# Per-unit stage timetables for the post-scan phase, with the last unit's output stages split into two half-width passes that borrow scan buffers

A Trainium2 kernel in Tile, reviewed for correctness before it was run.

## The reference

~~~python
import numpy as np
import jax
import jax.numpy as jnp
def _softmax(x, axis=-1):
    return jax.nn.softmax(x, axis=axis)
def _gelu(x):
    return jax.nn.gelu(x, approximate=True)
def _silu(x):
    return jax.nn.silu(x)
def _sigmoid(x):
    return jax.nn.sigmoid(x)
def _layernorm(x, axis=-1, eps=1e-05):
    m = jnp.mean(x, axis=axis, keepdims=True)
    v = jnp.var(x, axis=axis, keepdims=True)
    return (x - m) / jnp.sqrt(v + eps)
def _scatter_add(tgt, idx, src, axis=0):
    return tgt.at[idx].add(src)
def _segment_sum(src, seg, n):
    return jax.ops.segment_sum(src, seg, n)
kernel_name = 'mk_seq_preln_d1_jaxref_r8_28c167'
def setup_inputs(seed: int=0):
    np.random.seed(seed)
    _w = jnp.asarray
    def _L0_attn_setup():
        import jax, jax.numpy as jnp
        import numpy as np
        D_MODEL = 256
        D_INNER = 256
        D_XB = 64
        D_STATE = 32
        DT_RANK = 128
        D_FF = 704
        BATCH = 2
        SEQ = 128
        EPS = 1e-05
        def _rmsnorm(x, w):
            var = jnp.mean(jnp.square(x), axis=-1, keepdims=True)
            return x * jax.lax.rsqrt(var + EPS) * w
        def _selective_scan(x, dt, A, B, C):
            b, l, g, p = x.shape
            n = A.shape[-1]
            def step(h, inp):
                x_t, dt_t, B_t, C_t = inp
                dA = jnp.exp(dt_t[..., None] * A)
                h = dA * h + (dt_t * x_t)[..., None] * B_t[:, :, None, :]
                y = jnp.einsum('bgpn,bgn->bgp', h, C_t)
                return (h, y)
            h0 = jnp.zeros((b, g, p, n), x.dtype)
            xs = tuple((jnp.moveaxis(a, 1, 0) for a in (x, dt, B, C)))
            _, ys = jax.lax.scan(step, h0, xs)
            return jnp.moveaxis(ys, 0, 1)
        def _mamba(u, in_proj_w, dt_proj_w, dt_proj_b, A_log, D_param, out_proj_w):
            b, l, _ = u.shape
            zxbcdt = u @ in_proj_w.T
            splits = np.cumsum([D_INNER, D_XB, D_XB, D_INNER]).tolist()
            z, x, Bc, Cc, dt_raw = jnp.split(zxbcdt, splits, axis=-1)
            dt = jax.nn.softplus(dt_raw @ dt_proj_w.T + dt_proj_b)
            g = D_INNER // D_STATE
            g_kv = D_XB // D_STATE
            rep = g // g_kv
            x = jnp.repeat(x.reshape(b, l, g_kv, D_STATE), rep, axis=2)
            Bm = jnp.repeat(Bc.reshape(b, l, g_kv, D_STATE), rep, axis=2)
            Cm = Cc.reshape(b, l, g, D_STATE)
            A = -jnp.exp(A_log).reshape(g, D_STATE, D_STATE)
            dt = dt.reshape(b, l, g, D_STATE)
            y = _selective_scan(x, dt, A, Bm, Cm).reshape(b, l, D_INNER)
            y = y + x.reshape(b, l, D_INNER) * D_param
            y = y * jax.nn.silu(z)
            return y @ out_proj_w.T
        def _forward(hidden_states, in_proj_w, dt_proj_w, dt_proj_b, A_log, D_param, out_proj_w, gate_w, up_w, down_w, norm1_w, norm2_w):
            h = hidden_states + _mamba(_rmsnorm(hidden_states, norm1_w), in_proj_w, dt_proj_w, dt_proj_b, A_log, D_param, out_proj_w)
            xn = _rmsnorm(h, norm2_w)
            mlp = jax.nn.silu(xn @ gate_w.T) * (xn @ up_w.T) @ down_w.T
            return h + mlp
        key = jax.random.key(seed)
        ks = jax.random.split(key, 8)
        s = lambda k, shape, scale=0.02: jax.random.normal(k, shape, jnp.float32) * scale
        proj_dim = 2 * D_INNER + 2 * D_XB + DT_RANK
        return {'hidden_states': jax.random.normal(ks[0], (BATCH, SEQ, D_MODEL), jnp.float32), 'in_proj_w': s(ks[1], (proj_dim, D_MODEL)), 'dt_proj_w': s(ks[2], (D_INNER, DT_RANK)), 'dt_proj_b': jnp.full((D_INNER,), -4.6, jnp.float32), 'A_log': jnp.log(jnp.tile(jnp.arange(1, D_STATE + 1, dtype=jnp.float32), (D_INNER, 1))), 'D_param': jnp.ones((D_INNER,), jnp.float32), 'out_proj_w': s(ks[3], (D_MODEL, D_INNER)), 'gate_w': s(ks[4], (D_FF, D_MODEL)), 'up_w': s(ks[5], (D_FF, D_MODEL)), 'down_w': s(ks[6], (D_MODEL, D_FF)), 'norm1_w': jnp.ones((D_MODEL,), jnp.float32), 'norm2_w': jnp.ones((D_MODEL,), jnp.float32)}
    _L0_attn_in = _L0_attn_setup()
    def _L0_ffn_setup():
        import jax, jax.numpy as jnp
        import numpy as np
        B, S, D, H = (4, 256, 256, 1024)
        def fwht(x):
            orig_shape = x.shape
            n = orig_shape[-1]
            x = x.reshape(-1, n)
            h = 1
            while h < n:
                xb = x.reshape(-1, n // (2 * h), 2, h)
                a = xb[:, :, 0, :]
                b = xb[:, :, 1, :]
                x = jnp.stack([a + b, a - b], axis=2).reshape(-1, n)
                h *= 2
            scale = jnp.asarray(1.0 / np.sqrt(n), dtype=x.dtype)
            return (x * scale).reshape(orig_shape)
        key = jax.random.key(seed)
        kx, k1, k2, k3 = jax.random.split(key, 4)
        x = jax.random.normal(kx, (B, S, D), dtype=jnp.float32)
        W1 = jax.random.normal(k1, (H, D), dtype=jnp.float32) * (1.0 / np.sqrt(D))
        W2 = jax.random.normal(k2, (D, H), dtype=jnp.float32) * (1.0 / np.sqrt(H))
        W3 = jax.random.normal(k3, (H, D), dtype=jnp.float32) * (1.0 / np.sqrt(D))
        return {'x': x, 'W1': W1, 'W2': W2, 'W3': W3}
    _L0_ffn_in = _L0_ffn_setup()
    _d = {'L0_attn_hidden_states': _L0_attn_in['hidden_states'], 'L0_attn_in_proj_w': _L0_attn_in['in_proj_w'], 'L0_attn_dt_proj_w': _L0_attn_in['dt_proj_w'], 'L0_attn_dt_proj_b': _L0_attn_in['dt_proj_b'], 'L0_attn_A_log': _L0_attn_in['A_log'], 'L0_attn_D_param': _L0_attn_in['D_param'], 'L0_attn_out_proj_w': _L0_attn_in['out_proj_w'], 'L0_attn_gate_w': _L0_attn_in['gate_w'], 'L0_attn_up_w': _L0_attn_in['up_w'], 'L0_attn_down_w': _L0_attn_in['down_w'], 'L0_attn_norm1_w': _L0_attn_in['norm1_w'], 'L0_attn_norm2_w': _L0_attn_in['norm2_w'], 'L0_ffn_W1': _L0_ffn_in['W1'], 'L0_ffn_W2': _L0_ffn_in['W2'], 'L0_ffn_W3': _L0_ffn_in['W3']}
    _x0 = _d['L0_attn_hidden_states']
    _d['L0_attn_hidden_states'] = jax.random.normal(jax.random.fold_in(jax.random.key(seed), 1), (4, 1024, 256), dtype=_x0.dtype)
    del _x0
    return _d
def reference(L0_attn_hidden_states, L0_attn_in_proj_w, L0_attn_dt_proj_w, L0_attn_dt_proj_b, L0_attn_A_log, L0_attn_D_param, L0_attn_out_proj_w, L0_attn_gate_w, L0_attn_up_w, L0_attn_down_w, L0_attn_norm1_w, L0_attn_norm2_w, L0_ffn_W1, L0_ffn_W2, L0_ffn_W3):
    def _L0_attn_ref(hidden_states, in_proj_w, dt_proj_w, dt_proj_b, A_log, D_param, out_proj_w, gate_w, up_w, down_w, norm1_w, norm2_w):
        import jax, jax.numpy as jnp
        import numpy as np
        D_MODEL = 256
        D_INNER = 256
        D_XB = 64
        D_STATE = 32
        DT_RANK = 128
        D_FF = 704
        BATCH = 2
        SEQ = 128
        EPS = 1e-05
        def _rmsnorm(x, w):
            var = jnp.mean(jnp.square(x), axis=-1, keepdims=True)
            return x * jax.lax.rsqrt(var + EPS) * w
        def _selective_scan(x, dt, A, B, C):
            b, l, g, p = x.shape
            n = A.shape[-1]
            def step(h, inp):
                x_t, dt_t, B_t, C_t = inp
                dA = jnp.exp(dt_t[..., None] * A)
                h = dA * h + (dt_t * x_t)[..., None] * B_t[:, :, None, :]
                y = jnp.einsum('bgpn,bgn->bgp', h, C_t)
                return (h, y)
            h0 = jnp.zeros((b, g, p, n), x.dtype)
            xs = tuple((jnp.moveaxis(a, 1, 0) for a in (x, dt, B, C)))
            _, ys = jax.lax.scan(step, h0, xs)
            return jnp.moveaxis(ys, 0, 1)
        def _mamba(u, in_proj_w, dt_proj_w, dt_proj_b, A_log, D_param, out_proj_w):
            b, l, _ = u.shape
            zxbcdt = u @ in_proj_w.T
            splits = np.cumsum([D_INNER, D_XB, D_XB, D_INNER]).tolist()
            z, x, Bc, Cc, dt_raw = jnp.split(zxbcdt, splits, axis=-1)
            dt = jax.nn.softplus(dt_raw @ dt_proj_w.T + dt_proj_b)
            g = D_INNER // D_STATE
            g_kv = D_XB // D_STATE
            rep = g // g_kv
            x = jnp.repeat(x.reshape(b, l, g_kv, D_STATE), rep, axis=2)
            Bm = jnp.repeat(Bc.reshape(b, l, g_kv, D_STATE), rep, axis=2)
            Cm = Cc.reshape(b, l, g, D_STATE)
            A = -jnp.exp(A_log).reshape(g, D_STATE, D_STATE)
            dt = dt.reshape(b, l, g, D_STATE)
            y = _selective_scan(x, dt, A, Bm, Cm).reshape(b, l, D_INNER)
            y = y + x.reshape(b, l, D_INNER) * D_param
            y = y * jax.nn.silu(z)
            return y @ out_proj_w.T
        def _forward(hidden_states, in_proj_w, dt_proj_w, dt_proj_b, A_log, D_param, out_proj_w, gate_w, up_w, down_w, norm1_w, norm2_w):
            h = hidden_states + _mamba(_rmsnorm(hidden_states, norm1_w), in_proj_w, dt_proj_w, dt_proj_b, A_log, D_param, out_proj_w)
            xn = _rmsnorm(h, norm2_w)
            mlp = jax.nn.silu(xn @ gate_w.T) * (xn @ up_w.T) @ down_w.T
            return h + mlp
        return _forward(hidden_states, in_proj_w, dt_proj_w, dt_proj_b, A_log, D_param, out_proj_w, gate_w, up_w, down_w, norm1_w, norm2_w)
    def _L0_ffn_ref(x, W1, W2, W3):
        import jax, jax.numpy as jnp
        import numpy as np
        B, S, D, H = (4, 256, 256, 1024)
        def fwht(x):
            orig_shape = x.shape
            n = orig_shape[-1]
            x = x.reshape(-1, n)
            h = 1
            while h < n:
                xb = x.reshape(-1, n // (2 * h), 2, h)
                a = xb[:, :, 0, :]
                b = xb[:, :, 1, :]
                x = jnp.stack([a + b, a - b], axis=2).reshape(-1, n)
                h *= 2
            scale = jnp.asarray(1.0 / np.sqrt(n), dtype=x.dtype)
            return (x * scale).reshape(orig_shape)
        up_gate = jnp.einsum('bsd,hd->bsh', x, W1)
        up_lin = jnp.einsum('bsd,hd->bsh', x, W3)
        hidden = jax.nn.silu(up_gate) * up_lin
        hidden = fwht(hidden)
        out = jnp.einsum('bsh,dh->bsd', hidden, W2)
        return out
    x = L0_attn_hidden_states
    x = x + _L0_attn_ref(_layernorm(x, axis=-1), L0_attn_in_proj_w, L0_attn_dt_proj_w, L0_attn_dt_proj_b, L0_attn_A_log, L0_attn_D_param, L0_attn_out_proj_w, L0_attn_gate_w, L0_attn_up_w, L0_attn_down_w, L0_attn_norm1_w, L0_attn_norm2_w)
    x = x + _L0_ffn_ref(_layernorm(x, axis=-1), L0_ffn_W1, L0_ffn_W2, L0_ffn_W3)
    return x
_drawn_inputs = setup_inputs
def setup_inputs(seed=0):
    import zlib
    import numpy as np
    out = dict(_drawn_inputs(seed))
    spreads = {'L0_attn_dt_proj_b': (-4.599999904632568, 0.6),
     'L0_attn_D_param': (1.0, 0.6),
     'L0_attn_norm1_w': (1.0, 0.6),
     'L0_attn_norm2_w': (1.0, 0.6)}
    factors = {'L0_attn_in_proj_w': 5.19,
     'L0_attn_dt_proj_w': 8.0,
     'L0_attn_A_log': 8.0,
     'L0_attn_out_proj_w': 4.884,
     'L0_attn_gate_w': 21.813,
     'L0_attn_up_w': 19.537,
     'L0_attn_down_w': 19.649,
     'L0_ffn_W1': 8.0,
     'L0_ffn_W2': 8.0,
     'L0_ffn_W3': 8.0}
    for name, (base, spread) in spreads.items():
        noise = np.random.default_rng([zlib.crc32(name.encode()), seed]).standard_normal(out[name].shape)
        drawn = base * np.exp(spread * noise) if base else spread * noise
        out[name] = jnp.asarray(drawn.astype(out[name].dtype))
    for name, factor in factors.items():
        out[name] = (out[name] * factor).astype(out[name].dtype)
    return out
~~~

## The kernel before

This version passed the check below.

~~~python
from collections import defaultdict
from contextlib import ExitStack
from functools import partial
import concourse.bass as bass
import concourse.tile as tile
from concourse import mybir
from concourse._compat import with_exitstack
F32 = mybir.dt.float32
AF = mybir.ActivationFunctionType
ALU = mybir.AluOpType
PSUM = bass.MemoryType.PSUM
DRAM = bass.MemoryType.DRAM
P = 128
BATCH, SEQ, DM = 4, 1024, 256
DFF = 704
HID = 1024
T = 512
TT = T // P
EPS = 1e-5
CZ, CXB, CC, CDT = 0, 256, 384, 640
@with_exitstack
def tile_block(ctx: ExitStack, tc: tile.TileContext, a, out):
    nc = tc.nc
    wp = ctx.enter_context(tc.tile_pool(name="w", bufs=1))
    p1 = ctx.enter_context(tc.tile_pool(name="p1", bufs=1))
    p2 = ctx.enter_context(tc.tile_pool(name="p2", bufs=2))
    p3 = ctx.enter_context(tc.tile_pool(name="p3", bufs=3))
    pda = ctx.enter_context(tc.tile_pool(name="pda", bufs=4))
    sm = ctx.enter_context(tc.tile_pool(name="sm", bufs=4))
    dr = ctx.enter_context(tc.tile_pool(name="dr", bufs=2, space=DRAM))
    ps_b = ctx.enter_context(tc.tile_pool(name="ps_b", bufs=1, space=PSUM))
    ps_x = ctx.enter_context(tc.tile_pool(name="ps_x", bufs=1, space=PSUM))
    ps_y = ctx.enter_context(tc.tile_pool(name="ps_y", bufs=1, space=PSUM))
    ps_m = ctx.enter_context(tc.tile_pool(name="ps_m", bufs=4, space=PSUM))
    ctx.enter_context(tc.manual_schedule())
    def dense_psum():
        return ps_m.tile([P, T], F32, tag="dense", name="dense")
    def load(name, shape, src, dtype=F32):
        t = wp.tile(shape, dtype, tag=name, name=name)
        nc.sync.dma_start(out=t, in_=src)
        return t
    def load_x(u):
        u["x"] = p3.tile([P, TT, DM], F32, tag="x", name="x")
        b, c = u["b"], u["c"]
        nc.sync.dma_start(
            out=u["x"], in_=a["x"][b, c * T : (c + 1) * T, :].rearrange("(t p) d -> p t d", p=P)
        )
    us = [{"b": b, "c": c} for b in range(BATCH) for c in range(SEQ // T)]
    load_x(us[0])
    ident = load("ident", [P, P], a["ident"])
    n1 = load("n1", [P, 2], a["n1"])
    win = load("win", [P, 2, 768], a["win"].rearrange("(k p) f -> p k f", p=P))
    dtw = load("dtw", [P, DM], a["dtw"])
    dtb = load("dtb", [P, 2], a["dtb"])
    nega = load("nega", [P, 64], a["alog"])
    n2 = load("n2", [P, 2], a["n2"])
    dpar = load("dpar", [P, 2], a["dpar"])
    rsel = load("rsel", [P, 8, 32], a["rsel"])
    mhalf = wp.tile([P, TT], F32, tag="mhalf", name="mhalf")
    nc.vector.memset(mhalf, -0.5)
    w2h = wp.tile([P, 8, DM], F32, tag="w2h", name="w2h")
    W = {}
    def load_weights():
        W["wo"] = load("wo", [P, 2, DM], a["wo"].rearrange("(k p) f -> p k f", p=P))
        W["wg"] = load("wg", [P, 2, DFF], a["wg"].rearrange("(k p) f -> p k f", p=P))
        W["wu"] = load("wu", [P, 2, DFF], a["wu"].rearrange("(k p) f -> p k f", p=P))
        wd = W["wd"] = wp.tile([P, 6, DM], F32, tag="wd", name="wd")
        nc.sync.dma_start(
            out=wd[:, 0:5, :], in_=a["wd"][0:640, :].rearrange("(k p) f -> p k f", p=P)
        )
        nc.sync.dma_start(out=wd[0:64, 5, :], in_=a["wd"][640:DFF, :])
        W["had"] = load("had", [P, P], a["had"])
        big = W["big"] = p1.tile([P, 8, T], F32, tag="big", name="w2big")
        nc.sync.dma_start(out=big[:, :, 0:DM], in_=a["w2"].rearrange("(k p) f -> p k f", p=P))
    def load_weights2():
        W["w1"] = load("w1", [P, 2, HID], a["w1"].rearrange("(k p) f -> p k f", p=P))
        W["w3"] = load("w3", [P, 2, HID], a["w3"].rearrange("(k p) f -> p k f", p=P))
    load_x(us[1])
    def scale_win():
        for k in range(2):
            nc.vector.tensor_scalar(win[:, k, :], win[:, k, :], n1[:, k : k + 1], None, ALU.mult)
    def scale_weights():
        wo, wg, wu = (W[n] for n in ("wo", "wg", "wu"))
        nc.vector.tensor_scalar(wo, wo, 0.5, None, ALU.mult)
        for k in range(2):
            nc.vector.tensor_scalar(wg[:, k, :], wg[:, k, :], n2[:, k : k + 1], None, ALU.mult)
            nc.vector.tensor_scalar(wu[:, k, :], wu[:, k, :], n2[:, k : k + 1], None, ALU.mult)
    def hadamard(step):
        big = W["big"]
        src, dst = big[:, :, 0:DM], big[:, :, DM:T]
        if step % 2:
            src, dst = dst, src
        h = 1 << step
        for lo in range(8):
            if lo & h:
                continue
            nc.gpsimd.tensor_tensor(dst[:, lo, :], src[:, lo, :], src[:, lo + h, :], ALU.add)
            nc.gpsimd.tensor_tensor(dst[:, lo + h, :], src[:, lo, :], src[:, lo + h, :], ALU.subtract)
    def hadamard_end(k):
        pw = dense_psum().rearrange("p (k d) -> p k d", k=2)
        for j in range(2):
            nc.tensor.matmul(
                pw[:, j, :], lhsT=W["had"], rhs=W["big"][:, k + j, DM:T], start=True, stop=True
            )
        nc.scalar.mul(w2h[:, k : k + 2, :], pw, 1.0 / 32.0)
    def row_stats(u, src, ts, centred=True):
        if 0 in ts:
            u["mv"] = sm.tile([P, 2, TT], F32, tag="mv", name="mv")
        for t in ts:
            junk = p1.tile([P, DM], F32, tag="junk", name="junk")
            nm, ms = u["mv"][:, 0, t : t + 1], u["mv"][:, 1, t : t + 1]
            if centred:
                nc.scalar.activation(
                    junk, src[:, t, :], AF.Identity, scale=-1.0 / (16 * DM), accum_out=nm
                )
            nc.scalar.activation(
                junk,
                src[:, t, :],
                AF.Square,
                bias=nm if centred else 0.0,
                scale=1.0 / 16,
                accum_out=ms,
            )
    def rsqrt_eps(dst, var):
        nc.gpsimd.tensor_scalar(dst, var, EPS, 1.0, ALU.add, ALU.mult)
        nc.gpsimd.tensor_tensor(dst, dst, mhalf, ALU.pow)
    def scaled_rows(dst, src, scale, bias, ts):
        for t in ts:
            nc.scalar.activation(
                dst[:, t, :],
                src[:, t, :],
                AF.Identity,
                bias=bias[:, t : t + 1] if bias is not None else 0.0,
                scale=scale[:, t : t + 1],
            )
    def transposes(u, src):
        u["pt"] = [dense_psum() for _ in range(2)]
        for k in range(2):
            for t in range(TT):
                nc.tensor.transpose(
                    u["pt"][k][:, t * P : (t + 1) * P], src[:, t, k * P : (k + 1) * P], ident
                )
    def transposed(u, name):
        u[name] = p3.tile([P, 2, T], F32, tag="T", name=name)
        for k in range(2):
            nc.scalar.copy(u[name][:, k, :], u["pt"][k])
    def project(w, col, n, src):
        dst = dense_psum()
        for k in range(2):
            nc.tensor.matmul(
                dst[:n],
                lhsT=w[:, k, col : col + n],
                rhs=src[:, k, :],
                start=(k == 0),
                stop=(k == 1),
            )
        return dst
    todo = defaultdict(lambda: defaultdict(list))
    def at(tick, lane, fn, *args):
        todo[tick][lane].append(partial(fn, *args))
    def run(tick, lane):
        for fn in todo[tick].pop(lane, ()):
            fn()
    def gated(tick, u, dst, wa, wb, chunks, src):
        g = [{} for _ in chunks]
        def pe(i, name, w):
            c, n = chunks[i]
            g[i][name] = project(W[w], c * P, n, u[src])
        def silus():
            for i, (_, n) in enumerate(chunks):
                g[i]["si"] = p3.tile([P, T], F32, tag="si", name="si")
                nc.scalar.activation(g[i]["si"][:n], g[i]["pg"][:n], AF.Silu)
        def up(i):
            n = chunks[i][1]
            g[i]["up"] = p3.tile([P, T], F32, tag="up", name="up")
            nc.scalar.copy(g[i]["up"][:n], g[i]["pu"][:n])
        def product(i):
            c, n = chunks[i]
            nc.gpsimd.tensor_tensor(u[dst][:n, c, :], g[i]["si"][:n], g[i]["up"][:n], ALU.mult)
        three = len(chunks) == 3
        steps = [(i, *s) for s in (("pg", wa), ("pu", wb)) for i in range(len(chunks))]
        for k, step in enumerate(steps):
            at(tick + k // 2, "PE", pe, *step)
        at(tick + 1, "ACTend" if three else "ACT", silus)
        at(tick + 2, "ACT", up, 0)
        for i in range(1, len(chunks)):
            at(tick + 2, "ACTend", up, i)
        at(tick + 2, "POOL", product, 0)
        for i in range(1, len(chunks)):
            at(tick + 3, "POOL", product, i)
    def add_rows(tick, u, lhs, rhs, per_tick, lane="PE"):
        po = {}
        def pe(t):
            if t % 2 == 0:
                po[t // 2] = dense_psum().rearrange("p (t d) -> p t d", t=2)
            left, right = lhs(), rhs()
            n = len(left)
            for k in range(n):
                nc.tensor.matmul(
                    po[t // 2][:, t % 2, :],
                    lhsT=left[k][:, t * P : (t + 1) * P],
                    rhs=right[k],
                    start=(k == 0),
                    stop=(k == n - 1),
                )
        def add(i):
            hr = u["hr"][:, 2 * i : 2 * i + 2, :]
            nc.vector.tensor_tensor(hr, hr, po[i], ALU.add)
        for t in range(TT):
            at(tick + t // per_tick, lane, pe, t)
            if t % 2:
                at(tick + t // per_tick + 1, "DVE", add, t // 2)
    def pre(u, H):
        s = {}
        def small():
            s["small"] = t = sm.tile([P, 4, TT], F32, tag="s", name="s")
            rr, nmr = t[:, 0, :], t[:, 1, :]
            nc.gpsimd.tensor_scalar(rr, u["mv"][:, 1, :], 1.0 + EPS, EPS * EPS, ALU.mult, ALU.add)
            nc.gpsimd.tensor_tensor(rr, rr, mhalf, ALU.pow)
            nc.gpsimd.tensor_tensor(nmr, u["mv"][:, 0, :], rr, ALU.mult)
            nc.gpsimd.tensor_scalar(nmr, nmr, 16.0, None, ALU.mult)
            s["rr"], s["nmr"] = rr, nmr
        def small_end():
            r1, nm1 = (s["small"][:, i, :] for i in (2, 3))
            rsqrt_eps(r1, u["mv"][:, 1, :])
            nc.gpsimd.tensor_tensor(nm1, u["mv"][:, 0, :], r1, ALU.mult)
            nc.gpsimd.tensor_scalar(nm1, nm1, 16.0, None, ALU.mult)
            u["r1"], u["nm1"] = r1, nm1
        def un(ts):
            if 0 in ts:
                s["un"] = p1.tile([P, TT, DM], F32, tag="tok", name="un")
            scaled_rows(s["un"], u["x"], s["rr"], s["nmr"], ts)
        def pe_x():
            s["px"] = project(win, CXB, P, u["ut"])
            s["pr"] = project(win, CDT, P, u["ut"])
        def act_x():
            s["xb"] = p2.tile([P, T], F32, tag="tmp", name="xb")
            nc.scalar.copy(s["xb"], s["px"])
            s["raw"] = p2.tile([P, T], F32, tag="tmp", name="raw")
            nc.scalar.copy(s["raw"], s["pr"])
        def dma_xb():
            u["xbd"] = dr.tile([P, T], F32, tag="xbd", name="xbd")
            nc.sync.dma_start(out=u["xbd"], in_=s["xb"])
        def dma_xr(kv):
            if kv == 0:
                u["xr"] = p2.tile([P, 2, T], F32, tag="xr", name="xr")
            for b in range(4):
                rows = u["xbd"][32 * kv + 8 * b : 32 * kv + 8 * b + 8, :]
                nc.sync.dma_start(
                    out=u["xr"][32 * b : 32 * b + 32, kv, :],
                    in_=rows.unsqueeze(0).broadcast_to([4, 8, T]),
                )
        def pe_dt():
            s["pv"] = [dense_psum() for _ in range(2)]
            for h in range(2):
                nc.tensor.matmul(
                    s["pv"][h], lhsT=dtw[:, h * P : (h + 1) * P], rhs=s["raw"], start=True, stop=True
                )
        def act_dt(h):
            if h == 0:
                for n in ("dt", "du"):
                    s[n] = [p2.tile([P, T], F32, tag=n, name=n) for _ in range(2)]
                u["dtd"] = dr.tile([2, 32, 4, T], F32, tag="dtd", name="dtd")
                u["ud"] = dr.tile([2, 32, 4, T], F32, tag="ud", name="ud")
            nc.scalar.activation(s["dt"][h], s["pv"][h], AF.Softplus, bias=dtb[:, h : h + 1])
        def dma_dt(h):
            nc.sync.dma_start(out=u["dtd"][h].rearrange("m b t -> b m t"), in_=s["dt"][h])
        def make_u(h, eng):
            eng.tensor_tensor(s["du"][h], s["dt"][h], u["xr"][:, h, :], ALU.mult)
        def dma_u(h):
            nc.sync.dma_start(out=u["ud"][h].rearrange("m b t -> b m t"), in_=s["du"][h])
        def pe_c(h):
            s["pc"] = project(win, CC + h * P, P, u["ut"])
        def act_c(h):
            if h == 0:
                u["cd"] = dr.tile([2, P, T], F32, tag="cd", name="cd")
            s["cc", h] = p2.tile([P, T], F32, tag="tmp", name="cc")
            nc.scalar.copy(s["cc", h], s["pc"])
        def dma_c(h):
            nc.sync.dma_start(out=u["cd"][h], in_=s["cc", h])
        def pe_z(h):
            s["pz"] = project(win, CZ + h * P, P, u["ut"])
        def act_z(h):
            if h == 0:
                u["zs"] = p2.tile([P, 2, T], F32, tag="zs", name="zs")
            nc.scalar.activation(u["zs"][:, h, :], s["pz"], AF.Tanh, scale=0.5)
        def dve_z(h):
            zs = u["zs"][:, h, :]
            nc.vector.scalar_tensor_tensor(zs, zs, 1.0, s["pz"], ALU.add, ALU.mult)
        if H == 0:
            at(-45, "ACT", row_stats, u, u["x"], range(TT))
            at(-39, "POOL", small)
            at(-37, "POOL", small_end)
            at(-32, "ACT", un, range(TT))
            at(-30, "PE", lambda: transposes(u, s["un"]))
            at(-30, "ACTend", transposed, u, "ut")
            at(-24, "PE", pe_x)
            at(-23, "ACT", act_x)
            at(-23, "SP", dma_xb)
            at(-22, "SP", dma_xr, 0)
            at(-16, "PE", pe_dt)
            at(-16, "PE", pe_c, 0)
            at(-15, "PE", pe_z, 0)
            at(-15, "ACT", act_dt, 0)
            at(-13, "DVE", make_u, 0, nc.vector)
            at(-13, "SP", dma_dt, 0)
            at(-13, "SP", dma_u, 0)
            at(-12, "ACT", act_c, 0)
            at(-12, "ACT", act_dt, 1)
            at(-12, "ACT", act_z, 0)
            at(-11, "DVE", dve_z, 0)
            at(-3, "SP", dma_c, 0)
            at(0, "SP", dma_xr, 1)
        else:
            if H > 32:
                at(H - 54, "SP", load_x, u)
            at(H - 45, "ACTend", lambda: row_stats(u, u["x"], (0, 1)))
            at(H - 43, "ACTend", lambda: row_stats(u, u["x"], (2, 3)))
            at(H - 39, "POOL", small)
            at(H - 37, "POOL", small_end)
            at(H - 32, "ACT", un, (0, 1))
            at(H - 31, "ACT", un, (2, 3))
            at(H - 30, "PE", lambda: transposes(u, s["un"]))
            at(H - 30, "ACTend", transposed, u, "ut")
            at(H - 24, "PE", pe_x)
            at(H - 23, "ACT", act_x)
            at(H - 22, "SP", dma_xb)
            at(H - 19, "SPend", dma_xr, 0)
            at(H - 17, "SPend", dma_xr, 1)
            at(H - 16, "PE", pe_dt)
            at(H - 16, "PE", pe_c, 0)
            at(H - 15, "PE", pe_z, 0)
            at(H - 15, "ACT", act_dt, 0)
            at(H - 15, "ACT", act_dt, 1)
            at(H - 14, "ACT", act_c, 0)
            at(H - 14, "ACT", act_z, 0)
            at(H - 13, "DVE", dve_z, 0)
            at(H - 13, "POOL", make_u, 0, nc.gpsimd)
            at(H - 13, "SPend", dma_dt, 0)
            at(H - 11, "SPend", dma_c, 0)
            at(H - 11, "SPend", dma_u, 0)
        at(H - 10, "PE", pe_c, 1)
        at(H - 9, "ACT", act_c, 1)
        at(H - 9, "PE", pe_z, 1)
        at(H - 8, "ACT", act_z, 1)
        at(H - 8, "DVE", dve_z, 1)
        at(H - 1, "SPend", dma_c, 1)
        at(H + 5, "SPend", dma_dt, 1)
        at(H + 5, "POOL", make_u, 1, nc.gpsimd)
        at(H + 7, "SPend", dma_u, 1)
    def post(u, E):
        s = {}
        def hr(ts):
            if 0 in ts:
                u["hr"] = p2.tile([P, TT, DM], F32, tag="hr", name="hr")
            scaled_rows(u["hr"], u["x"], u["r1"], u["nm1"], ts)
        def small2():
            t = sm.tile([P, 2, TT], F32, tag="s2", name="s2")
            r3 = t[:, 1, :]
            rsqrt_eps(r3, u["mv"][:, 1, :])
            s["r3"] = r3
        def small3():
            t = sm.tile([P, 2, TT], F32, tag="s2", name="s2")
            nm, r4 = t[:, 0, :], t[:, 1, :]
            nm16, var = u["mv"][:, 0, :], u["mv"][:, 1, :]
            rsqrt_eps(r4, var)
            nc.gpsimd.tensor_tensor(nm, nm16, r4, ALU.mult)
            nc.gpsimd.tensor_scalar(nm, nm, 16.0, None, ALU.mult)
            s["r4"], s["nm"] = r4, nm
        def hn(scale, bias):
            s["tok"] = p1.tile([P, TT, DM], F32, tag="tok", name="hn")
            scaled_rows(s["tok"], u["hr"], s[scale], s[bias] if bias else None, range(TT))
        def big(name):
            u[name] = p1.tile([P, 8, T], F32, tag="big", name=name)
        def store():
            b, c = u["b"], u["c"]
            nc.sync.dma_start(
                out=out[b, c * T : (c + 1) * T, :].rearrange("(t p) d -> p t d", p=P), in_=u["hr"]
            )
        at(E + 3, "ACT", hr, (0, 1))
        at(E + 4, "ACT", hr, (2, 3))
        add_rows(
            E + 3,
            u,
            lambda: [u["yt"][:, k, :] for k in range(2)],
            lambda: [W["wo"][:, k, :] for k in range(2)],
            4,
            "PEend",
        )
        at(E + 5, "ACTend", lambda: row_stats(u, u["hr"], (0, 1), False))
        at(E + 6, "ACTend", lambda: row_stats(u, u["hr"], (2, 3), False))
        at(E + 7, "POOL", small2)
        at(E + 8, "ACT", hn, "r3", None)
        at(E + 9, "PE", lambda: transposes(u, s["tok"]))
        at(E + 9, "ACTend", transposed, u, "ht")
        at(E + 9, "POOL", lambda: nc.gpsimd.tensor_tensor(u["hr"], u["hr"], u["x"], ALU.add))
        at(E + 10, "PE", big, "m")
        sizes = [min(P, DFF - c * P) for c in range(6)]
        chunks = list(enumerate(sizes))
        for i in range(2):
            gated(E + 10 + 3 * i, u, "m", "wg", "wu", chunks[3 * i : 3 * i + 3], "ht")
        add_rows(
            E + 18,
            u,
            lambda: [u["m"][:n, c, :] for c, n in enumerate(sizes)],
            lambda: [W["wd"][:n, c, :] for c, n in enumerate(sizes)],
            1,
        )
        at(E + 20, "ACTend", lambda: row_stats(u, u["hr"], (0, 1)))
        at(E + 22, "ACTend", lambda: row_stats(u, u["hr"], (2, 3)))
        at(E + 23, "POOL", small3)
        at(E + 24, "ACT", hn, "r4", "nm")
        at(E + 25, "PE", lambda: transposes(u, s["tok"]))
        at(E + 25, "ACTend", transposed, u, "xt")
        at(E + 26, "PE", big, "g")
        chunks8 = [(c, P) for c in range(8)]
        for i in range(3):
            gated(E + 26 + 3 * i, u, "g", "w1", "w3", chunks8[3 * i : 3 * i + 3], "xt")
        add_rows(
            E + 36,
            u,
            lambda: [u["g"][:, c, :] for c in range(8)],
            lambda: [w2h[:, c, :] for c in range(8)],
            1,
        )
        at(E + 43, "SPend", store)
    an = nega.rearrange("p (h j b a) -> p h j b a", h=2, j=4, b=4)
    NQ = 16 * len(us)
    qs = [
        {"u": us[q // 16], "h": q // 8 % 2, "j": q // 2 % 4, "g": q % 2, "n": q % 16}
        for q in range(NQ)
    ]
    def spread(s, dst, src):
        m = 8 * s["j"] + 4 * s["g"]
        rows = s["u"][src][s["h"], m : m + 4].rearrange("q b t -> q (b t)")
        nc.sync.dma_start(
            out=dst.rearrange("p b t -> p (b t)"),
            in_=rows.unsqueeze(0).broadcast_to([32, 4, 4 * T]),
        )
    def dma_da(q):
        s = qs[q]
        s["da"] = pda.tile([P, 4, T], F32, tag="da", name="da")
        spread(s, s["da"], "dtd")
    def dma_ub(q):
        s = qs[q]
        s["ub"] = p2.tile([P, 4, T], F32, tag="ub", name="ub")
        spread(s, s["ub"], "ud")
    def dma_br(q):
        u, h = qs[q]["u"], qs[q]["h"]
        u["br", h] = p2.tile([P, T], F32, tag="br", name="br")
        nc.sync.dma_start(
            out=u["br", h],
            in_=u["xbd"][64 + 32 * h : 96 + 32 * h, :].unsqueeze(1).broadcast_to([32, 4, T]),
        )
    def dma_cr(q):
        s = qs[q]
        if s["g"]:
            s["cr"] = qs[q - 1]["cr"]
            return
        s["cr"] = p2.tile([P, T], F32, tag="cr", name="cr")
        src = s["u"]["cd"][s["h"], 32 * s["j"] : 32 * s["j"] + 32, :]
        nc.sync.dma_start(out=s["cr"], in_=src.unsqueeze(1).broadcast_to([32, 4, T]))
    def exp(q, b):
        s = qs[q]
        da = s["da"][:, b, :]
        nc.scalar.activation(
            da, da, AF.Exp, scale=an[:, s["h"], s["j"], b, s["g"] : s["g"] + 1]
        )
    def carry_of(s):
        return s["u"]["carry"][:, s["h"], s["j"], :, s["g"]]
    def times_b(q, b0):
        s = qs[q]
        u = s["u"]
        first = s["n"] % 8 == 0 and b0 == 0
        if first:
            u["pb"] = ps_b.tile([P, T], F32, tag="b", name="pb")
            nc.scalar.copy(u["pb"], u["br", s["h"]])
        s["bx"] = ps_x.tile([P, 2, T], F32, tag="bx", name="bx")
        by = u["br", s["h"]] if first else u["pb"]
        nc.vector.tensor_tensor(
            s["bx"], s["ub"][:, b0 : b0 + 2, :], by.unsqueeze(1).broadcast_to([P, 2, T]), ALU.mult
        )
    def scan(q, b):
        s = qs[q]
        u = s["u"]
        da = s["da"][:, b, :]
        start = 0.0 if u["c"] == 0 else carry_of(s)[:, b : b + 1]
        nc.vector.tensor_tensor_scan(da, da, s["bx"][:, b % 2, :], start, ALU.mult, ALU.add)
    def times_c(q):
        s = qs[q]
        u = s["u"]
        if u["c"] == 0:
            if s["n"] == 0:
                kept = p2.tile([P, 2, 4, 4, 2], F32, tag="carry", name="carry")
                u["carry"] = us[us.index(u) + 1]["carry"] = kept
            nc.gpsimd.tensor_copy(carry_of(s), s["da"][:, :, T - 1])
        nc.gpsimd.tensor_tensor(
            s["da"], s["da"], s["cr"].unsqueeze(1).broadcast_to([P, 4, T]), ALU.mult
        )
    def sum_states(q):
        s = qs[q]
        u = s["u"]
        first, last = s["n"] % 8 == 0, s["n"] % 8 == 7
        if first:
            u["py"] = ps_y.tile([P, T], F32, tag="y", name="py")
        for b in range(4):
            nc.tensor.matmul(
                u["py"][32 * b : 32 * b + 32, :],
                lhsT=rsel[:, 2 * s["j"] + s["g"], :],
                rhs=s["da"][:, b, :],
                start=first,
                stop=last,
            )
        if last:
            at(2 * q + 4, "DVE", y_dx, u, s["h"])
            at(2 * q + 5, "POOL0", y_z, u, s["h"])
    def y_dx(u, h):
        if h == 0:
            u["yt"] = p3.tile([P, 2, T], F32, tag="T", name="yt")
        nc.vector.scalar_tensor_tensor(
            u["yt"][:, h, :], u["xr"][:, h, :], dpar[:, h : h + 1], u["py"], ALU.mult, ALU.add
        )
    def y_z(u, h):
        nc.gpsimd.tensor_tensor(u["yt"][:, h, :], u["yt"][:, h, :], u["zs"][:, h, :], ALU.mult)
    for k, u in enumerate(us):
        pre(u, 32 * k)
        post(u, 32 * k + 32)
    def weights_ready():
        nc.scalar.activation(nega, nega, AF.Exp)
        nc.vector.tensor_scalar(nega, nega, -1.0, None, ALU.mult)
    at(-31, "ACT", weights_ready)
    at(-34, "DVE", scale_win)
    at(1, "SPend", load_weights)
    at(15, "SPend", load_weights2)
    at(16, "DVE", scale_weights)
    for i in range(3):
        at(11 + 2 * i, "POOL", hadamard, i)
    for i in range(4):
        at(18 + i, "PE", hadamard_end, 2 * i)
    for q in range(0, NQ, 8):
        at(max(2 * q - 8, -22), "SPend", dma_br, q)
    def has(q):
        return 0 <= q < NQ
    tick = min(todo)
    while todo:
        q, half = divmod(tick, 2)
        run(tick, "PE")
        run(tick, "ACT")
        if has(q + 1):
            for b in (2 * half, 2 * half + 1):
                exp(q + 1, b)
        if has(q):
            times_b(q, 2 * half)
            scan(q, 2 * half)
        run(tick, "DVE")
        if has(q):
            scan(q, 2 * half + 1)
        run(tick, "POOL0")
        if half == 0 and has(q - 1):
            times_c(q - 1)
        run(tick, "POOL")
        if half == 1 and has(q - 1):
            sum_states(q - 1)
        run(tick, "PEend")
        run(tick, "ACTend")
        run(tick, "SP")
        if half == 1:
            if has(q + 2):
                dma_ub(q + 2)
            if has(q + 3):
                dma_da(q + 3)
            if has(q + 2):
                dma_cr(q + 2)
        run(tick, "SPend")
        assert not todo[tick], (tick, list(todo[tick]))
        del todo[tick]
        tick += 1
def _laid_out(i):
    import numpy as np
    b, j, r = np.meshgrid(np.arange(4), np.arange(4), np.arange(8), indexing="ij")
    half = (32 * j + 8 * b + r).reshape(-1)
    order = np.concatenate([half, P + half])
    def cols(v):
        return v.reshape(2, P).T
    rsel = np.zeros((32, 4, 8, 32), np.float32)
    for m in range(8):
        for q in range(4):
            rsel[:, q, m, 4 * m + q] = 1.0
    had = np.ones((1, 1), np.float32)
    while had.shape[0] < P:
        had = np.block([[had, had], [had, -had]])
    w = {k.split("_", 2)[2]: v for k, v in i.items()}
    win = w["in_proj_w"].T
    laid = {
        "x": w["hidden_states"],
        "win": np.concatenate([win[:, order], win[:, 256:]], axis=1),
        "dtw": w["dt_proj_w"].T[:, order],
        "dtb": cols(w["dt_proj_b"][order]),
        "alog": w["A_log"].reshape(64, 4, 32).transpose(2, 1, 0).reshape(P, 64),
        "dpar": cols(w["D_param"][order]),
        "wo": w["out_proj_w"].T[order],
        "wg": w["gate_w"].T,
        "wu": w["up_w"].T,
        "wd": w["down_w"].T,
        "n1": cols(w["norm1_w"]),
        "n2": cols(w["norm2_w"]),
        "w1": w["W1"].T,
        "w2": w["W2"].T,
        "w3": w["W3"].T,
        "ident": np.eye(P, dtype=np.float32),
        "rsel": rsel.reshape(P, 8, 32),
        "had": had.astype(np.float32),
    }
    return {k: np.ascontiguousarray(v) for k, v in laid.items()}
def kernel(**inputs):
    import concourse.bacc as bacc
    import numpy as np
    from concourse.bass_utils import run_bass_kernel_spmd
    laid = _laid_out({k: np.asarray(v) for k, v in inputs.items()})
    nc = bacc.Bacc("TRN2", target_bir_lowering=False, num_devices=1)
    aps = {
        k: nc.dram_tensor(f"in_{k}", v.shape, mybir.dt.from_np(v.dtype), kind="ExternalInput").ap()
        for k, v in laid.items()
    }
    out = nc.dram_tensor("out_0", (BATCH, SEQ, DM), F32, kind="ExternalOutput").ap()
    with tile.TileContext(nc) as tc:
        tile_block(tc, aps, out)
    r = run_bass_kernel_spmd(nc, [{f"in_{k}": v for k, v in laid.items()}], core_ids=[0])
    return r.results[0]["out_0"]
~~~

## The change

The tick offsets of the `post` stages move into tables. Early units keep their timing, the next-to-last unit gets a tighter timetable, and the last unit runs as two 256-token halves that interleave so the drain after the final scan step is shorter. The halves keep their own state in `v` and narrow every matmul, activation and product to `N` columns. They place their token tiles and gated products in the `ub` and `da` slots that the scan no longer needs.

~~~diff
--- before.py
+++ after.py
@@ -17,8 +17,15 @@
 T = 512
 TT = T // P
 EPS = 1e-5
 CZ, CXB, CC, CDT = 0, 256, 384, 640
+def _when(hr, st1, s2, hn1, tr1, m, dn, s3, hn2, tr2, g, o2, st, per):
+    return {"hr": hr, "o1": 3, "st1": st1, "s2": s2, "hn1": hn1, "tr1": tr1, "m": m, "dn": dn,
+            "s3": s3, "hn2": hn2, "tr2": tr2, "g": g, "o2": o2, "st": st, "per": per}
+WHEN = _when(3, 5, 7, 8, 9, (10, 13), 18, 23, 24, 25, (26, 29, 32), 36, 43, 1)
+WHEN_NEXT = _when(3, 5, 7, 7, 8, (9, 12), 16, 21, 21, 22, (23, 26, 29), 33, 38, 2)
+WHEN_A = _when(2, 5, 6, 7, 8, (9, 12), 21, 23, 24, 25, (26, 29, 32), 37, 44, 2)
+WHEN_B = _when(3, 6, 7, 8, 14, (15, 18), 22, 25, 26, 34, (35, 38, 41), 45, 48, 2)
 @with_exitstack
 def tile_block(ctx: ExitStack, tc: tile.TileContext, a, out):
     nc = tc.nc
     wp = ctx.enter_context(tc.tile_pool(name="w", bufs=1))
@@ -122,9 +129,9 @@
                 accum_out=ms,
             )
     def rsqrt_eps(dst, var):
         nc.gpsimd.tensor_scalar(dst, var, EPS, 1.0, ALU.add, ALU.mult)
-        nc.gpsimd.tensor_tensor(dst, dst, mhalf, ALU.pow)
+        nc.gpsimd.tensor_tensor(dst, dst, mhalf[:, : dst.shape[1]], ALU.pow)
     def scaled_rows(dst, src, scale, bias, ts):
         for t in ts:
             nc.scalar.activation(
                 dst[:, t, :],
@@ -132,26 +139,26 @@
                 AF.Identity,
                 bias=bias[:, t : t + 1] if bias is not None else 0.0,
                 scale=scale[:, t : t + 1],
             )
-    def transposes(u, src):
+    def transposes(u, src, n=TT):
         u["pt"] = [dense_psum() for _ in range(2)]
         for k in range(2):
-            for t in range(TT):
+            for t in range(n):
                 nc.tensor.transpose(
                     u["pt"][k][:, t * P : (t + 1) * P], src[:, t, k * P : (k + 1) * P], ident
                 )
-    def transposed(u, name):
+    def transposed(u, name, n=TT):
         u[name] = p3.tile([P, 2, T], F32, tag="T", name=name)
         for k in range(2):
-            nc.scalar.copy(u[name][:, k, :], u["pt"][k])
-    def project(w, col, n, src):
+            nc.scalar.copy(u[name][:, k, 0 : n * P], u["pt"][k][:, 0 : n * P])
+    def project(w, col, n, src, N=T):
         dst = dense_psum()
         for k in range(2):
             nc.tensor.matmul(
-                dst[:n],
+                dst[:n, :N],
                 lhsT=w[:, k, col : col + n],
-                rhs=src[:, k, :],
+                rhs=src[:, k, :N],
                 start=(k == 0),
                 stop=(k == 1),
             )
         return dst
@@ -160,24 +167,26 @@
         todo[tick][lane].append(partial(fn, *args))
     def run(tick, lane):
         for fn in todo[tick].pop(lane, ()):
             fn()
-    def gated(tick, u, dst, wa, wb, chunks, src):
+    def gated(tick, u, dst, wa, wb, chunks, src, N):
         g = [{} for _ in chunks]
         def pe(i, name, w):
             c, n = chunks[i]
-            g[i][name] = project(W[w], c * P, n, u[src])
+            g[i][name] = project(W[w], c * P, n, u[src], N=N)
         def silus():
             for i, (_, n) in enumerate(chunks):
                 g[i]["si"] = p3.tile([P, T], F32, tag="si", name="si")
-                nc.scalar.activation(g[i]["si"][:n], g[i]["pg"][:n], AF.Silu)
+                nc.scalar.activation(g[i]["si"][:n, :N], g[i]["pg"][:n, :N], AF.Silu)
         def up(i):
             n = chunks[i][1]
             g[i]["up"] = p3.tile([P, T], F32, tag="up", name="up")
-            nc.scalar.copy(g[i]["up"][:n], g[i]["pu"][:n])
+            nc.scalar.copy(g[i]["up"][:n, :N], g[i]["pu"][:n, :N])
         def product(i):
             c, n = chunks[i]
-            nc.gpsimd.tensor_tensor(u[dst][:n, c, :], g[i]["si"][:n], g[i]["up"][:n], ALU.mult)
+            nc.gpsimd.tensor_tensor(
+                u[dst][:n, c, :], g[i]["si"][:n, :N], g[i]["up"][:n, :N], ALU.mult
+            )
         three = len(chunks) == 3
         steps = [(i, *s) for s in (("pg", wa), ("pu", wb)) for i in range(len(chunks))]
         for k, step in enumerate(steps):
             at(tick + k // 2, "PE", pe, *step)
@@ -187,27 +196,27 @@
             at(tick + 2, "ACTend", up, i)
         at(tick + 2, "POOL", product, 0)
         for i in range(1, len(chunks)):
             at(tick + 3, "POOL", product, i)
-    def add_rows(tick, u, lhs, rhs, per_tick, lane="PE"):
+    def add_rows(tick, u, lhs, rhs, per_tick, lane="PE", n=TT):
         po = {}
         def pe(t):
             if t % 2 == 0:
                 po[t // 2] = dense_psum().rearrange("p (t d) -> p t d", t=2)
             left, right = lhs(), rhs()
-            n = len(left)
-            for k in range(n):
+            last = len(left) - 1
+            for k in range(last + 1):
                 nc.tensor.matmul(
                     po[t // 2][:, t % 2, :],
                     lhsT=left[k][:, t * P : (t + 1) * P],
                     rhs=right[k],
                     start=(k == 0),
-                    stop=(k == n - 1),
+                    stop=(k == last),
                 )
         def add(i):
             hr = u["hr"][:, 2 * i : 2 * i + 2, :]
             nc.vector.tensor_tensor(hr, hr, po[i], ALU.add)
-        for t in range(TT):
+        for t in range(n):
             at(tick + t // per_tick, lane, pe, t)
             if t % 2:
                 at(tick + t // per_tick + 1, "DVE", add, t // 2)
     def pre(u, H):
@@ -347,84 +356,111 @@
         at(H - 1, "SPend", dma_c, 1)
         at(H + 5, "SPend", dma_dt, 1)
         at(H + 5, "POOL", make_u, 1, nc.gpsimd)
         at(H + 7, "SPend", dma_u, 1)
-    def post(u, E):
+    def post(u, E, when, t0=0, n=TT, own=False):
         s = {}
+        v = {}
+        N = n * P
+        pairs = [(t, t + 1) for t in range(0, n, 2)]
+        def rows(name):
+            return u[name][:, t0 : t0 + n]
+        def wide(name):
+            return p2.tile([P, 4, T], F32, tag="ub", name=name)[:, 0:2, :].rearrange(
+                "p b (s d) -> p (b s) d", s=2
+            )[:, 0:n, :]
         def hr(ts):
             if 0 in ts:
-                u["hr"] = p2.tile([P, TT, DM], F32, tag="hr", name="hr")
-            scaled_rows(u["hr"], u["x"], u["r1"], u["nm1"], ts)
+                if t0 == 0:
+                    u["hr"] = p2.tile([P, TT, DM], F32, tag="hr", name="hr")
+                v["hr"] = rows("hr")
+            scaled_rows(v["hr"], rows("x"), rows("r1"), rows("nm1"), ts)
         def small2():
             t = sm.tile([P, 2, TT], F32, tag="s2", name="s2")
-            r3 = t[:, 1, :]
-            rsqrt_eps(r3, u["mv"][:, 1, :])
+            r3 = t[:, 1, :n]
+            rsqrt_eps(r3, v["mv"][:, 1, :n])
             s["r3"] = r3
         def small3():
             t = sm.tile([P, 2, TT], F32, tag="s2", name="s2")
-            nm, r4 = t[:, 0, :], t[:, 1, :]
-            nm16, var = u["mv"][:, 0, :], u["mv"][:, 1, :]
+            nm, r4 = t[:, 0, :n], t[:, 1, :n]
+            nm16, var = v["mv"][:, 0, :n], v["mv"][:, 1, :n]
             rsqrt_eps(r4, var)
             nc.gpsimd.tensor_tensor(nm, nm16, r4, ALU.mult)
             nc.gpsimd.tensor_scalar(nm, nm, 16.0, None, ALU.mult)
             s["r4"], s["nm"] = r4, nm
         def hn(scale, bias):
-            s["tok"] = p1.tile([P, TT, DM], F32, tag="tok", name="hn")
-            scaled_rows(s["tok"], u["hr"], s[scale], s[bias] if bias else None, range(TT))
+            if own:
+                if bias is None:
+                    s["tok"] = wide("hn")
+            else:
+                s["tok"] = p1.tile([P, TT, DM], F32, tag="tok", name="hn")
+            scaled_rows(s["tok"], v["hr"], s[scale], s[bias] if bias else None, range(n))
         def big(name):
-            u[name] = p1.tile([P, 8, T], F32, tag="big", name=name)
+            if own:
+                t = pda.tile([P, 4, T], F32, tag="da", name=name)
+                v[name] = t.rearrange("p b (s t) -> p (b s) t", s=2)
+            else:
+                v[name] = p1.tile([P, 8, T], F32, tag="big", name=name)
+        def plus_x():
+            nc.gpsimd.tensor_tensor(v["hr"], v["hr"], rows("x"), ALU.add)
         def store():
-            b, c = u["b"], u["c"]
+            b, lo = u["b"], u["c"] * T + t0 * P
             nc.sync.dma_start(
-                out=out[b, c * T : (c + 1) * T, :].rearrange("(t p) d -> p t d", p=P), in_=u["hr"]
+                out=out[b, lo : lo + N, :].rearrange("(t p) d -> p t d", p=P), in_=v["hr"]
             )
-        at(E + 3, "ACT", hr, (0, 1))
-        at(E + 4, "ACT", hr, (2, 3))
+        for i, ts in enumerate(pairs):
+            at(E + when["hr"] + i, "ACT", hr, ts)
         add_rows(
-            E + 3,
-            u,
-            lambda: [u["yt"][:, k, :] for k in range(2)],
+            E + when["o1"],
+            v,
+            lambda: [u["yt"][:, k, t0 * P : t0 * P + N] for k in range(2)],
             lambda: [W["wo"][:, k, :] for k in range(2)],
             4,
             "PEend",
-        )
-        at(E + 5, "ACTend", lambda: row_stats(u, u["hr"], (0, 1), False))
-        at(E + 6, "ACTend", lambda: row_stats(u, u["hr"], (2, 3), False))
-        at(E + 7, "POOL", small2)
-        at(E + 8, "ACT", hn, "r3", None)
-        at(E + 9, "PE", lambda: transposes(u, s["tok"]))
-        at(E + 9, "ACTend", transposed, u, "ht")
-        at(E + 9, "POOL", lambda: nc.gpsimd.tensor_tensor(u["hr"], u["hr"], u["x"], ALU.add))
-        at(E + 10, "PE", big, "m")
+            n,
+        )
+        for i, ts in enumerate(pairs):
+            at(E + when["st1"] + i, "ACTend", lambda ts=ts: row_stats(v, v["hr"], ts, False))
+        at(E + when["s2"], "POOL", small2)
+        lane = "ACTend" if when["hn1"] == when["s2"] else "ACT"
+        at(E + when["hn1"], lane, hn, "r3", None)
+        at(E + when["tr1"], "PE", lambda: transposes(v, s["tok"], n))
+        at(E + when["tr1"], "ACTend", transposed, v, "ht", n)
+        at(E + when["tr1"], "POOL", plus_x)
+        at(E + when["m"][0], "PE", big, "m")
         sizes = [min(P, DFF - c * P) for c in range(6)]
         chunks = list(enumerate(sizes))
-        for i in range(2):
-            gated(E + 10 + 3 * i, u, "m", "wg", "wu", chunks[3 * i : 3 * i + 3], "ht")
+        for i, t in enumerate(when["m"]):
+            gated(E + t, v, "m", "wg", "wu", chunks[3 * i : 3 * i + 3], "ht", N)
         add_rows(
-            E + 18,
-            u,
-            lambda: [u["m"][:n, c, :] for c, n in enumerate(sizes)],
+            E + when["dn"],
+            v,
+            lambda: [v["m"][:n, c, :] for c, n in enumerate(sizes)],
             lambda: [W["wd"][:n, c, :] for c, n in enumerate(sizes)],
-            1,
-        )
-        at(E + 20, "ACTend", lambda: row_stats(u, u["hr"], (0, 1)))
-        at(E + 22, "ACTend", lambda: row_stats(u, u["hr"], (2, 3)))
-        at(E + 23, "POOL", small3)
-        at(E + 24, "ACT", hn, "r4", "nm")
-        at(E + 25, "PE", lambda: transposes(u, s["tok"]))
-        at(E + 25, "ACTend", transposed, u, "xt")
-        at(E + 26, "PE", big, "g")
+            when["per"],
+            n=n,
+        )
+        for i, ts in enumerate(pairs):
+            t = E + when["dn"] + 2 * (i + 1) // when["per"]
+            at(t, "ACTend", lambda ts=ts: row_stats(v, v["hr"], ts))
+        at(E + when["s3"], "POOL", small3)
+        lane = "ACTend" if when["hn2"] == when["s3"] else "ACT"
+        at(E + when["hn2"], lane, hn, "r4", "nm")
+        at(E + when["tr2"], "PE", lambda: transposes(v, s["tok"], n))
+        at(E + when["tr2"], "ACTend", transposed, v, "xt", n)
+        at(E + when["g"][0], "PE", big, "g")
         chunks8 = [(c, P) for c in range(8)]
-        for i in range(3):
-            gated(E + 26 + 3 * i, u, "g", "w1", "w3", chunks8[3 * i : 3 * i + 3], "xt")
+        for i, t in enumerate(when["g"]):
+            gated(E + t, v, "g", "w1", "w3", chunks8[3 * i : 3 * i + 3], "xt", N)
         add_rows(
-            E + 36,
-            u,
-            lambda: [u["g"][:, c, :] for c in range(8)],
+            E + when["o2"],
+            v,
+            lambda: [v["g"][:, c, :] for c in range(8)],
             lambda: [w2h[:, c, :] for c in range(8)],
-            1,
-        )
-        at(E + 43, "SPend", store)
+            when["per"],
+            n=n,
+        )
+        at(E + when["st"], "SPend", store)
     an = nega.rearrange("p (h j b a) -> p h j b a", h=2, j=4, b=4)
     NQ = 16 * len(us)
     qs = [
         {"u": us[q // 16], "h": q // 8 % 2, "j": q // 2 % 4, "g": q % 2, "n": q % 16}
@@ -523,9 +559,16 @@
     def y_z(u, h):
         nc.gpsimd.tensor_tensor(u["yt"][:, h, :], u["yt"][:, h, :], u["zs"][:, h, :], ALU.mult)
     for k, u in enumerate(us):
         pre(u, 32 * k)
-        post(u, 32 * k + 32)
+        E = 32 * k + 32
+        if k < len(us) - 2:
+            post(u, E, WHEN)
+        elif k == len(us) - 2:
+            post(u, E, WHEN_NEXT)
+        else:
+            post(u, E, WHEN_A, 0, 2, True)
+            post(u, E, WHEN_B, 2, 2, True)
     def weights_ready():
         nc.scalar.activation(nega, nega, AF.Exp)
         nc.vector.tensor_scalar(nega, nega, -1.0, None, ALU.mult)
     at(-31, "ACT", weights_ready)
~~~

## The check

The check is the build for the chip, then a run in the instruction-level simulator with its race detector on. The run must end, and the outputs must be finite and agree with the reference within bounds. The ways it can end:

A. it passes
B. a data race: two accesses to the same memory (SBUF, PSUM or DRAM) that nothing orders, a PSUM bank conflict among them
C. a semaphore race: a wait that different increments can meet, or an increment or clear that is not ordered with a wait and can change what the wait sees
D. deadlock or hang: instructions wait on each other for ever, whether the build finds the cycle, the simulator stops, or the run times out
E. NaN or inf turns up in an output or on the way
F. wrong values: finite, but they differ from the reference by more than the check allows
G. a read of memory that was never written or still holds another tile's data, or an access out of bounds
H. the build refuses the kernel: no space, an operand or instruction that the hardware rules do not allow, or a check of the builder such as low-precision accumulation
I. the chip stops the program with an error

## The review, before the run

Notation: eK is tick E+K of the last unit, with E = 256.

**PSUM `dense`, 4 banks (least trusted).** A three-chunk `gated` at t holds 2 banks at t and 4 at t+1, dropping to 1 after the silus. At t+2 it holds 3, then 0.
- Unit 6 against unit 5's tail: at tick 232 unit 5's last `po` plus two transposes make 3. Safe.
- e34: A's last two `pu` plus B's two transposes make exactly 4. Safe.
- e37: B's `pu0`, A's `po` and B's `pu1`, `pu2` make 4. Safe.
- e14 is over. A's second m group (`(9, 12)`) still issues two `pu` in lane PE, with one `pu` left from e13. B's `tr1` of 14 then adds two `pt`. In code order that is five live tiles on four banks, because `up(0)`, which frees the first, sits in the later ACT lane.

Whether e14 matters depends on what `manual_schedule` fixes. If it fixes order per engine, the first write of `pt[1]` waits on ACT's copy of `pu0`. That copy needs only a matmul already issued at e13, and nothing ahead of it on ACT waits on the blocked transpose. There is no cycle, only a short PE stall. If slots are granted strictly in global code order, the build would report a slot deadlock. The earlier version never exceeds four in code order, so it gives no precedent.

**`da` slots (4 bufs).** The last scan tiles, q124 to q127, are read until `sum_states` at tick 257 at the latest. mA, mB, gA and gB are first written at 267, 273, 284 and 293, in call order, and nothing allocates the tag afterwards. Safe.

**`ub` slots (2 bufs).** q126 and q127 are last read by `times_b` by tick 255. A's and B's `tok` take the slots at 263 and 264. The second `hn` rewrites `s["tok"]` at e24 and e26, after the `tr1` reads at e8 and e14. Safe.

**`big` (1 buf).** Unit 5's g is last read at 231. Unit 6's m is first written at 235 and last read at 241, and its g is first written at 249. Safe.

**Tag `T` (3 bufs).** The order is yt6, xt5, ht6, yt7, xt6, htA, htB, xtA, xtB. Each predecessor three back is finished: yt7 is read by both halves at 259 and htB comes at 270. Safe.

**`tok`, `si`, `up`, `mv`, `s2`, `hr`.** Groups stay three ticks apart, so the `si` and `up` products finish before the next group writes. The rest never exceed their bufs.

**Data order.**
- `y_z` runs in POOL0 at 259, before both halves' `o1` in PEend at 259.
- B's `hr` view is taken at 259, after A allocates the tile at 258.
- With `per` = 2, each `add` (DVE, dn+1 and dn+2) precedes its statistics in ACTend of the same tick.
- `hn1 == s2` and `hn2 == s3` move `hn` to ACTend, after POOL.
- The last m product of unit 6 is at 239 and `dn` is at 240. Its last g product is at 256 and `o2` is at 257.

**Shapes.** `da` viewed as `p (b s) t` is [128, 8, 256], matching `:N`. `wide` gives [128, 2, 256]. Transposes write 256 columns and `transposed` copies only those, so no unwritten PSUM is read. Row 5 of m uses 64 partitions in both write and read. `mhalf[:, : dst.shape[1]]` matches n. The output rows `c*T + t0*P` cover the two halves once each.

**PSUM flags and numerics.** Two groups share a bank in `add_rows`, but they run one after the other on disjoint columns. The PSUM page says `first_mm` clears bits and not data, so the finished columns survive. The arithmetic is unchanged.

**Semaphores and races.** No manual waits were added. A's store and B's add touch disjoint rows of `hr`.

The e14 overcommit resolves through an independent engine, so a pass is more likely than not.

A 0.66, B 0.03, C 0.01, D 0.18, E 0.01, F 0.03, G 0.03, H 0.04, I 0.01

Forecast: A.

## The result

The version passed the check. It also gave the right result on a Trainium2 chip.

## An earlier try

An earlier version of this change deadlocked:

~~~text
DeadlockException: Deadlock detected!
Tile hn_6186 (needed by I-6187, InstActivation from kernel.py::136) is waiting for a slot of tag 'ub' of pool 'p2' (bufs=2); all of that tag's slots are held by hr_6151, hr_6156.
If the tiles on a line above must be live at the same time, raise bufs= for their tag or give some of them another tag.
  line 667, in kernel: with tile.TileContext(nc) as tc:
~~~

From that version to this one:

~~~diff
--- before.py
+++ after.py
@@ -22,7 +22,7 @@
     return {"hr": hr, "o1": 3, "st1": st1, "s2": s2, "hn1": hn1, "tr1": tr1, "m": m, "dn": dn,
             "s3": s3, "hn2": hn2, "tr2": tr2, "g": g, "o2": o2, "st": st, "per": per}
 WHEN = _when(3, 5, 7, 8, 9, (10, 13), 18, 23, 24, 25, (26, 29, 32), 36, 43, 1)
-WHEN_NEXT = _when(3, 5, 7, 7, 8, (9, 12), 16, 21, 21, 22, (23, 26, 29), 32, 38, 2)
+WHEN_NEXT = _when(3, 5, 7, 7, 8, (9, 12), 16, 21, 21, 22, (23, 26, 29), 33, 38, 2)
 WHEN_A = _when(2, 5, 6, 7, 8, (9, 12), 21, 23, 24, 25, (26, 29, 32), 37, 44, 2)
 WHEN_B = _when(3, 6, 7, 8, 14, (15, 18), 22, 25, 26, 34, (35, 38, 41), 45, 48, 2)
 @with_exitstack
@@ -370,7 +370,9 @@
             )[:, 0:n, :]
         def hr(ts):
             if 0 in ts:
-                v["hr"] = wide("hr") if own else p2.tile([P, TT, DM], F32, tag="hr", name="hr")
+                if t0 == 0:
+                    u["hr"] = p2.tile([P, TT, DM], F32, tag="hr", name="hr")
+                v["hr"] = rows("hr")
             scaled_rows(v["hr"], rows("x"), rows("r1"), rows("nm1"), ts)
         def small2():
             t = sm.tile([P, 2, TT], F32, tag="s2", name="s2")
~~~

## Why

Ticks below are absolute: the last unit has E = 256 and the one before it has E = 224.

**`hr` and the `ub` slots.** The earlier try decides this place. It had `v["hr"] = wide("hr") if own else ...`, so each half of the last unit put its `hr` in tag `ub` of `p2`, which has two slots.
- In code order, half A's `hr` is first written at tick 258 and half B's at 259. They take the slots of the last two scan `ub` tiles, whose final reads by `times_b` end at tick 255.
- The next `ub` tile is half A's `hn`, first written at 263 by the activation in `scaled_rows`. By this count it is the waiter.
- Both holders come before it in code order. Their last uses are the stores, at 300 and 304.
- Half A's store needs the sums that follow from `hn`. Half B's later stages also need a `ub` slot for its own `hn`, behind the waiter. Neither holder can be released, and the tool named exactly these: `all of that tag's slots are held by hr_6151, hr_6156`.

In the passing version half A allocates `u["hr"]` in tag `hr`, and each half takes `v["hr"] = rows("hr")`. Half B takes its view at 259, after the allocation at 258. Tag `hr` has two slots. Unit 5's store is at 235, unit 6 holds its tile from 227 to 262, and unit 7's begins at 258, so two are live at most. After the scan, tag `ub` then serves only the two `hn` tiles, and each is rewritten for the second norm instead of allocated again.

**`o2` of the next-to-last unit.** Its last `gated` group is at offset 29 with two chunks. `product(1)` therefore lands at 29 + 3 = 32, in lane POOL. `add_rows` reads chunk 7 of `g` in lane PE, which runs before POOL within a tick. With `o2` at 33 the read follows the write. With 32, as in the earlier try, both matmul groups of that tick would be issued before the product they read. That outcome is not run, because the slot deadlock stopped the build first.

**Dense PSUM at tick 270.** In code order, half A's `pu0` is written at 269. Lane PE of 270 then writes `pu1`, `pu2` and half B's two `pt` tiles, which makes five live tiles on four slots. The waiter is `pt[1]`; the holder `pu0` precedes it; the releasing copy `up(0)` stands after the waiter, in lane ACT of 270. That copy needs the matmul of 269 and an `up` slot, and the first group's products at 267 and 268 are the last readers of the three `up` slots. Nothing before it on ACT needs the blocked transposes, so no cycle forms. The passing build agrees. A dependence of `up(0)` on those transposes would have closed a cycle (not run).

**`da` slots.** The last scan tiles are read until `sum_states` at 257. The four borrowed tiles are first written at 267, 273, 284 and 293, and the tag has four slots.

**Same-tick orders.** `y_z` runs in POOL0 at 259, and `o1` of both halves runs in PEend of that tick. Where `hn1` equals `s2`, or `hn2` equals `s3`, the code selects lane `"ACTend"`, which follows POOL. Placing them in ACT would look up `s["r3"]` or `s["r4"]` before the POOL stage of that tick had set it (not run).

**What is not settled.** No run separates the two edits of the last diff. The deadlock text concerns only the `hr` edit. Whether the tensor engine stalls at 270, and for how long, is not shown.

## On a chip

A simulator pass alone leaves open how the chip behaves where the two may differ: the Trainium skill's PSUM page says that colliding bank accesses are not arbitrated, raise an error and can give wrong data, and that `has_written` bits are kept per quadrant and column. Its ScalarE page adds that activations are table fits with an error budget. This version gave the right result on a Trainium2 chip, which speaks for that run; nothing shown covers other inputs and timings.

## The review in hindsight

The forecast was right. It found the one tick where the code asks for five tiles on four PSUM slots and settled it with "That copy needs only a matmul already issued at e13, and nothing ahead of it on ACT waits on the blocked transpose." Following the releasing instruction's own needs, instead of stopping at the overcommit, decided the letter.

It also placed the tight order correctly: "Its last g product is at 256 and `o2` is at 257." One tick less would have put the read before the write in code order.

There is one real flaw. Tag `hr` was covered only by "The rest never exceed their bufs", with no numbers. The lifetime of `hr` is what made the earlier try deadlock, since it lives until the store. The count takes one line from the tables: unit 5 stores at 235, unit 6 holds its tile from 227 to 262, and unit 7 begins at 258, so two slots suffice.

The 0.18 left on a deadlock rested on "If slots are granted strictly in global code order". The review left that condition open; the passing build shows that this later release on another engine was tolerated.

## What to carry to other kernels

When a tail phase borrows slots from an earlier phase, list every tile it puts in the tag with its first write and last use. A tile that lives until the final store must not fill a tag that an intermediate result of the same chain still needs. Where live tiles exceed the slots in code order, follow the releasing instruction: if it runs on another engine and needs nothing from the waiter, neither itself nor through the work before it on its engine, the build can pass, as it did here.
